# A change to a kernel

A Trainium2 kernel in Tile. Each change is traced through the code before it is run; then its result is given, and at the end why.

## The inputs

From the reference program:

~~~python
kernel_name = 'mk_adaln_d2_jaxref_r8_197e6f'
~~~

The reference program's inputs, by name, type and shape:

~~~text
L0_attn_x: float32 [16, 256, 128]
L0_attn_Wqkv: float32 [128, 384]
L0_attn_bqkv: float32 [384]
L0_attn_Wout: float32 [128, 128]
L0_attn_bout: float32 [128]
L0_attn_rel_emb: float32 [511, 8]
L0_ffn_router_w: float32 [128, 16]
L0_ffn_router_b: float32 [16]
L0_ffn_gate_up_proj: float32 [16, 128, 256]
L0_ffn_gate_up_bias: float32 [16, 256]
L0_ffn_down_proj: float32 [16, 128, 128]
L0_ffn_down_bias: float32 [16, 128]
L0_c: float32 [16, 128]
L0_wmod: float32 [128, 768]
L1_attn_Wk: float32 [128, 1024]
L1_attn_Wv: float32 [128, 1024]
L1_attn_Wo: float32 [1024, 128]
L1_attn_gate: float32 [16, 2]
L1_attn_freqs: float32 [16, 64]
L1_ffn_W_r: float32 [128, 128]
L1_ffn_W_k: float32 [128, 128]
L1_ffn_W_v: float32 [128, 128]
L1_ffn_mu_r: float32 [128]
L1_ffn_mu_k: float32 [128]
L1_c: float32 [16, 128]
L1_wmod: float32 [128, 768]
~~~

## The kernel

This version passes the check below.

~~~python
import math
from contextlib import ExitStack
import concourse.bass as bass
import concourse.tile as tile
from concourse import mybir
from concourse.bass import ts
from concourse.masks import make_identity
from concourse._compat import with_exitstack
F32 = mybir.dt.float32
AF = mybir.ActivationFunctionType
ALU = mybir.AluOpType
AX = mybir.AxisListType
ENG = mybir.EngineType
IN_ORDER = {ENG.PE, ENG.DVE, ENG.Activation, ENG.Pool}
P = 128
B, T, D = 16, 256, 128
NIT = T // P
NCH = B // 2
EPS = 1e-5
NH, DH = 16, 8
NU, NS = 2, 2
NR = NU * NS
ONES = 16
QSCALE = 1.0 / math.sqrt(DH)
NE, TOPK = 16, 4
ALPHA, LIMIT = 1.702, 7.0
GONE = -3.0e38
HD = 1024
NJ = HD // P
PHASE = 10.0
ROUND = 12582912.0
TWO_PI = 2.0 * math.pi
TWO_PI_IN = 6.283185
PI_IN = 3.1415925
TWO_PI_HI = 6.28125
TWO_PI_LO = TWO_PI - TWO_PI_HI
@with_exitstack
def tile_adaln_two_layers(ctx: ExitStack, tc: tile.TileContext, a: dict, out: bass.AP):
    nc = tc.nc
    const = ctx.enter_context(tc.tile_pool(name="const", bufs=1))
    small = ctx.enter_context(tc.tile_pool(name="small", bufs=4))
    def banks(stack):
        return [
            stack.enter_context(tc.tile_pool(name=nm, bufs=n, space=bass.MemoryType.PSUM))
            for nm, n in (("ps_s", 3), ("ps_t", 2), ("ps_m", 3))
        ]
    first = ExitStack()
    ps_s, ps_t, ps_m = banks(first)
    def load(name, shape, src):
        t = const.tile(shape, F32, tag=name, name=name)
        nc.sync.dma_start(t, src)
        return t
    ident = const.tile([P, P], F32, tag="ident", name="ident")
    make_identity(nc, ident)
    neg_half4 = const.tile([P, 4], F32, tag="neg_half4", name="neg_half4")
    nc.gpsimd.memset(neg_half4, -0.5)
    neg_half = neg_half4[:, 0:NIT]
    half_pi = const.tile([P, 1], F32, tag="half_pi", name="half_pi")
    nc.gpsimd.memset(half_pi, math.pi / 2)
    ramp = const.tile([P, NE], F32, tag="ramp", name="ramp")
    nc.gpsimd.iota(ramp, [[-1, NE]], base=NE, channel_multiplier=0, allow_small_or_imprecise_dtypes=True)
    inv_sqrt_t = const.tile([P, NIT], F32, tag="inv_sqrt_t", name="inv_sqrt_t")
    nc.gpsimd.iota(inv_sqrt_t, [[P, NIT]], base=1, channel_multiplier=1, allow_small_or_imprecise_dtypes=True)
    nc.gpsimd.tensor_tensor(inv_sqrt_t, inv_sqrt_t, neg_half, ALU.pow)
    setup = tc.tile_pool(name="setup", bufs=1)
    sp = setup.__enter__()
    def load_setup(name, shape, src):
        t = sp.tile(shape, F32, tag=name, name=name)
        nc.sync.dma_start(t, src)
        return t
    cT = [load_setup("cT0", [P, B], a["c0T"])]
    wmod = [load_setup("wmod0", [P, 6 * D], a["wmod0"])]
    cT.append(load_setup("cT1", [P, B], a["c1T"]))
    wmod.append(load_setup("wmod1", [P, 6 * D], a["wmod1"]))
    x = []
    for b in range(B):
        t = const.tile([P, NIT, D], F32, tag=f"x{b}", name=f"x{b}")
        x.append(t)
    def load_x(b):
        nc.sync.dma_start(x[b], a["x"][b].rearrange("(i p) d -> p i d", p=P))
    load_x(0)
    load_x(1)
    wq = load("wq", [P, NU, P], a["wq"])
    wk = load("wk", [P, NU, P], a["wk"])
    wv = load("wv", [P, P], a["wv"])
    bq = load("bq", [P, NR], a["bq"])
    of_head = load("of_head", [P, NS], a["of_head"])
    bk = load("bk", [P, NU], a["bk"])
    rel = load("rel", [P, T], a["rel"])
    bv_col = load("bv_col", [P, 1], a["bv"])
    wout = load("wout", [P, D], a["wout"])
    bout_bc = load("bout_bc", [P, D], a["bout"].partition_broadcast(P))
    wr = load("wr", [P, NE], a["router_w"])
    br_bc = load("br_bc", [P, NE], a["router_b"].partition_broadcast(P))
    for b in range(2, B):
        load_x(b)
    freqs = load("freqs", [P, NJ], a["freqs"])
    gates = const.tile([P, NJ, 2], F32, tag="gates", name="gates")
    by_parity = a["gate"].rearrange("(j two) c -> two j c", two=2)
    for i in range(2):
        nc.sync.dma_start(gates[i * 64 : (i + 1) * 64], by_parity[i].partition_broadcast(64))
    wr_now = load("wr_now", [P, D], a["WrT"])
    wk_now = load("wk_now", [P, D], a["WkT"])
    w_v = load("w_v", [P, D], a["WvT"])
    mu_r = load("mu_r", [P, 1], a["mu_r"])
    mu_k = load("mu_k", [P, 1], a["mu_k"])
    def gated(dst, src, tag):
        shape = list(dst.shape)
        sign = sp.tile(shape, F32, tag=f"{tag}_sign", name=f"{tag}_sign")
        nc.vector.tensor_scalar(sign, src, 0.0, 2.0, ALU.is_ge, ALU.mult)
        size = sp.tile(shape, F32, tag=f"{tag}_size", name=f"{tag}_size")
        nc.vector.scalar_tensor_tensor(size, sign, 1.0, src, ALU.subtract, ALU.mult)
        nc.vector.tensor_scalar(size, size, 0.25, None, ALU.max)
        nc.vector.scalar_tensor_tensor(dst, sign, 1.0, size, ALU.subtract, ALU.mult)
    mod, rows = [], []
    for n in range(2):
        sig = sp.tile([P, B], F32, tag=f"silu_sig{n}", name=f"silu_sig{n}")
        nc.scalar.activation(sig, cT[n], AF.Sigmoid)
        sc = sp.tile([P, B], F32, tag=f"silu{n}", name=f"silu{n}")
        nc.vector.tensor_mul(sc, cT[n], sig)
        pm = ps_m.tile([P, 6, B], F32, tag="m", name=f"pmod{n}")
        for k in range(6):
            nc.tensor.matmul(pm[:, k, :], wmod[n][:, ts(k, D)], sc, start=True, stop=True)
        m = const.tile([P, 6, B], F32, tag=f"mod{n}", name=f"mod{n}")
        nc.vector.tensor_copy(m, pm)
        for k in (1, 4):
            nc.vector.tensor_scalar(m[:, k, :], m[:, k, :], 1.0, None, ALU.add)
        mod.append(m)
        pg = ps_m.tile([B, 2, D], F32, tag="m", name=f"pgate{n}")
        for i, k in enumerate((2, 5)):
            nc.tensor.matmul(pg[:, i, :], sc, wmod[n][:, ts(k, D)], start=True, stop=True)
        g = const.tile([B, 2, D], F32, tag=f"gate_rows{n}", name=f"gate_rows{n}")
        gated(g, pg, f"gr{n}")
        rows.append(g)
    gaT1 = const.tile([P, B], F32, tag="gaT1", name="gaT1")
    gated(gaT1, mod[1][:, 2, :], "ga1")
    setup.__exit__(None, None, None)
    def spread(n, i, tag):
        dst = (const if i == 0 else late).tile([P, B, D], F32, tag=tag, name=tag)
        with tc.tile_pool(name=f"spread_{tag}", bufs=1) as pool:
            pick = pool.tile([B, B, P], F32, tag="pick", name=f"pick_{tag}")
            nc.vector.tensor_copy(pick, ident[0:B, 0:B].unsqueeze(2).to_broadcast([B, B, P]))
            for q in range(4):
                pb = ps_s.tile([P, 4, D], F32, tag="s", name=f"p_{tag}_{q}")
                for k in range(4):
                    nc.tensor.matmul(pb[:, k, :], pick[:, 4 * q + k, :], rows[n][:, i, :], start=True, stop=True)
                nc.any.tensor_copy(dst[:, 4 * q : 4 * q + 4, :], pb)
        return dst
    ga0 = spread(0, 0, "ga0")
    first.close()
    def modulated(b, n, shift, scale, dst, tag):
        stats = small.tile([P, NIT, nc.vector.BN_STATS_DIM], F32, tag="stats", name=f"stats_{tag}_{b}")
        mv = small.tile([P, NIT, nc.vector.BN_AGGR_DIM], F32, tag="mv", name=f"mv_{tag}_{b}")
        for i in range(NIT):
            nc.vector.bn_stats(stats[:, i, :], x[b][:, i, :])
            nc.vector.bn_aggr(mv[:, i, :], stats[:, i, :])
        rstd = small.tile([P, NIT], F32, tag="rstd", name=f"rstd_{tag}_{b}")
        nc.gpsimd.tensor_scalar(rstd, mv[:, :, 1], EPS, None, ALU.add)
        nc.gpsimd.tensor_tensor(rstd, rstd, neg_half, ALU.pow)
        hn = small.tile([P, NIT, D], F32, tag="hn", name=f"hn_{tag}_{b}")
        for i in range(NIT):
            nc.vector.tensor_scalar(
                hn[:, i, :], x[b][:, i, :], mv[:, i, 0:1], rstd[:, i : i + 1], ALU.subtract, ALU.mult
            )
        pt = ps_m.tile([P, NIT, P], F32, tag="m", name=f"pln_{tag}_{b}")
        for i in range(NIT):
            nc.tensor.transpose(pt[:, i, :], hn[:, i, :], ident)
        nc.scalar.activation(
            dst,
            pt.rearrange("p i t -> p (i t)"),
            AF.Identity,
            bias=mod[n][:, shift, b : b + 1],
            scale=mod[n][:, scale, b : b + 1],
        )
    with tc.tile_pool(name="moe_in", bufs=1) as moe_in:
        hT2 = [moe_in.tile([P, 2, T], F32, tag=f"hT2_{c}", name=f"hT2_{c}") for c in range(NCH)]
        def load_moe(name, shape, src):
            t = moe_in.tile(shape, F32, tag=name, name=name)
            nc.sync.dma_start(t, src)
            return t
        w_gu = load_moe("w_gu", [P, NE, 2 * D], a["gate_up"].rearrange("e h f -> h e f"))
        b_gu = load_moe("b_gu", [P, 2, NE], a["gate_up_b"])
        w_dn = load_moe("w_dn", [P, NE, D], a["down"].rearrange("e i h -> i e h"))
        b_dn = load_moe("b_dn", [NE, D], a["down_b"])
        score = [moe_in.tile([P, 4, NE], F32, tag=f"score{c}", name=f"score{c}") for c in range(NCH)]
        logit = [moe_in.tile([P, 4, NE], F32, tag=f"logit{c}", name=f"logit{c}") for c in range(NCH)]
        def route(c):
            lg = logit[c]
            shape = [P, 4, NE]
            def tl(nm):
                return small.tile(shape, F32, tag=f"rt_{nm}", name=f"rt_{nm}_{c}")
            def wide(t):
                return t.unsqueeze(2).to_broadcast(shape)
            left, top = lg, None
            for k in range(TOPK):
                if k:
                    yield "dve"
                most = small.tile([P, 4], F32, tag=f"rt_most{min(k, 1)}", name=f"rt_most_{c}_{k}")
                nc.vector.tensor_reduce(most, left, AX.X, ALU.max)
                top = top if k else most
                at = tl("at")
                nc.vector.tensor_tensor(at, left, wide(most), ALU.is_equal)
                nc.vector.tensor_tensor(at, at, ramp.unsqueeze(1).to_broadcast(shape), ALU.mult)
                first = small.tile([P, 4], F32, tag="rt_first", name=f"rt_first_{c}_{k}")
                nc.vector.tensor_reduce(first, at, AX.X, ALU.max)
                nc.vector.tensor_tensor(at, at, wide(first), ALU.is_equal)
                rest = tl("left")
                nc.vector.scalar_tensor_tensor(rest, at, GONE, left, ALU.mult, ALU.add)
                left = rest
            yield "dve"
            chosen = tl("chosen")
            nc.vector.tensor_tensor(chosen, left, lg, ALU.not_equal)
            e = tl("exp")
            nc.vector.tensor_tensor(e, lg, wide(top), ALU.subtract)
            nc.scalar.activation(e, e, AF.Exp)
            nc.vector.tensor_tensor(e, e, chosen, ALU.mult)
            total = small.tile([P, 4], F32, tag="rt_total", name=f"rt_total_{c}")
            nc.vector.tensor_reduce(total, e, AX.X, ALU.add)
            nc.vector.reciprocal(total, total)
            nc.vector.tensor_tensor(score[c], e, wide(total), ALU.mult)
        with ExitStack() as scope:
            ap = scope.enter_context(tc.tile_pool(name="attn", bufs=2))
            ap1 = scope.enter_context(tc.tile_pool(name="attn1", bufs=1))
            p_s, p_st, p_m = (
                scope.enter_context(tc.tile_pool(name=nm, bufs=n, space=bass.MemoryType.PSUM))
                for nm, n in (("pa_s", 1), ("pa_st", 1), ("pa_m", 2))
            )
            scope.enter_context(tc.manual_schedule(engines=IN_ORDER))
            v_aug = []
            for i in range(2):
                t = ap1.tile([P, 4, NH, 32], F32, tag=f"v_aug{i}", name=f"v_aug{i}")
                nc.gpsimd.memset(t, 0.0)
                nc.gpsimd.memset(t[:, :, :, DH : DH + 1], 1.0)
                v_aug.append(t)
            maxima = []
            for i in range(3):
                t = ap1.tile([P, NIT, P], F32, tag=f"maxima{i}", name=f"maxima{i}")
                nc.gpsimd.memset(t, 0.0)
                maxima.append(t)
            def bank(shape, nm):
                return p_m.tile(shape, F32, tag="m", name=nm)
            pb = bank([P, D], "pbias")
            nc.tensor.matmul(pb, bv_col.to_broadcast([P, P]), wout, start=True, stop=True)
            bias = ap1.tile([P, D], F32, tag="bias", name="bias")
            nc.vector.tensor_tensor(bias, pb, bout_bc, ALU.add)
            ga_bias = ap1.tile([P, B, D], F32, tag="ga_bias", name="ga_bias")
            nc.gpsimd.tensor_tensor(ga_bias, ga0, bias.unsqueeze(1).to_broadcast([P, B, D]), ALU.mult)
            qs, ks, outs = {}, {}, {}
            rounds = [(b, r) for b in range(B) for r in range(NR)]
            def scores(n):
                b, r = rounds[n]
                c, k = divmod(b, 2)
                s = p_s.tile([P, 4, NIT, T], F32, tag="s", name=f"s_{n}")
                for i in range(NIT):
                    for g in range(4):
                        rows_ = slice(32 * g, 32 * g + 32)
                        nc.tensor.matmul(
                            s[:, g, i, :],
                            qs[c][rows_, r, k, ts(i, P)],
                            ks[c][rows_, r // NS, k, :],
                            start=True,
                            stop=True,
                        )
                return s
            def row_maxima(n, s):
                mx = maxima[n % 3]
                nc.vector.tensor_reduce(
                    mx.rearrange("p i (g x) -> p g i x", x=32)[:, :, :, ONES], s, AX.X, ALU.max, negate=True
                )
                return mx
            def turned(n, mx):
                b, r = rounds[n]
                c, k = divmod(b, 2)
                pm = bank([P, NIT, P], f"pmx_{n}")
                for i in range(NIT):
                    nc.tensor.transpose(pm[:, i, :], mx[:, i, :], ident)
                q2 = ap.tile([P, T], F32, tag="q2", name=f"q2_{n}")
                nc.vector.tensor_tensor(q2, qs[c][:, r, k, :], pm.rearrange("p i t -> p (i t)"), ALU.add)
                return q2
            def weights(n, q2, e, half):
                b, r = rounds[n]
                c, k = divmod(b, 2)
                st = p_st.tile([P, 2, NIT, T], F32, tag="st", name=f"st_{n}_{half}")
                for i in range(NIT):
                    for g in range(2):
                        h = 2 * half + g
                        rows_ = slice(32 * h, 32 * h + 32)
                        nc.tensor.matmul(
                            st[:, g, i, :],
                            ks[c][rows_, r // NS, k, ts(i, P)],
                            q2[rows_, :],
                            start=True,
                            stop=True,
                        )
                nc.scalar.activation(e[:, 2 * half : 2 * half + 2, :, :], st, AF.Exp, scale=QSCALE)
            def values(n, e):
                b, r = rounds[n]
                c, k = divmod(b, 2)
                u, s = divmod(r, NS)
                v_cols = v_aug[c % 2].rearrange("p i h x -> p i (h x)")
                at = 256 * u + 16 * s
                po = bank([P, T], f"po_{n}")
                for i in range(NIT):
                    for g in range(4):
                        nc.tensor.matmul(
                            po[32 * g : 32 * g + 32, :],
                            v_cols[:, 2 * k + i, at + 64 * g : at + 64 * g + 32],
                            e[:, g, i, :],
                            start=(i == 0),
                            stop=(i == NIT - 1),
                        )
                if r == 0:
                    outs[b] = ap.tile([P, NU, T], F32, tag="o", name=f"o_{b}")
                o = outs[b][:, u, :]
                if s == 0:
                    nc.scalar.copy(o, po)
                else:
                    nc.vector.tensor_tensor(o, o, po, ALU.add)
            def normalized(c, tag):
                stats = small.tile([P, 4, nc.vector.BN_STATS_DIM], F32, tag="stats", name=f"stats_{tag}_{c}")
                mv = small.tile([P, 4, nc.vector.BN_AGGR_DIM], F32, tag="mv", name=f"mv_{tag}_{c}")
                rstd = small.tile([P, 4], F32, tag="rstd", name=f"rstd_{tag}_{c}")
                hn = ap.tile([P, 4, D], F32, tag="hn4", name=f"hn_{tag}_{c}")
                for k in range(2):
                    for i in range(2 * k, 2 * k + 2):
                        nc.vector.bn_stats(stats[:, i, :], x[2 * c + k][:, i % 2, :])
                        nc.vector.bn_aggr(mv[:, i, :], stats[:, i, :])
                    half = rstd[:, 2 * k : 2 * k + 2]
                    nc.gpsimd.tensor_scalar(half, mv[:, 2 * k : 2 * k + 2, 1], EPS, None, ALU.add)
                    nc.gpsimd.tensor_tensor(half, half, neg_half, ALU.pow)
                    for i in range(2 * k, 2 * k + 2):
                        nc.gpsimd.tensor_scalar(
                            hn[:, i, :],
                            x[2 * c + k][:, i % 2, :],
                            mv[:, i, 0:1],
                            rstd[:, i : i + 1],
                            ALU.subtract,
                            ALU.mult,
                        )
                    yield "dve"
                return hn
            def scaled(c, hn, shift, scale, dst, tag):
                pt = bank([P, 4, P], f"pln_{tag}_{c}")
                for i in range(4):
                    nc.tensor.transpose(pt[:, i, :], hn[:, i, :], ident)
                for k in range(2):
                    b = 2 * c + k
                    nc.scalar.activation(
                        dst[:, k, :],
                        pt[:, 2 * k : 2 * k + 2, :].rearrange("p i t -> p (i t)"),
                        AF.Identity,
                        bias=mod[0][:, shift, b : b + 1],
                        scale=mod[0][:, scale, b : b + 1],
                    )
            def project(c):
                hn = yield from normalized(c, "a0")
                yield "mid"
                hT = ap.tile([P, 2, T], F32, tag="hT", name=f"hT_{c}")
                h2 = hT.rearrange("p k t -> p (k t)")
                scaled(c, hn, 0, 1, hT, "a0")
                qx = ap.tile([P, NR, 2, T], F32, tag="qx", name=f"qx_{c}")
                kx = ap.tile([P, NU, 2, T], F32, tag="kx", name=f"kx_{c}")
                for u in range(NU):
                    yield "mid"
                    pq = bank([P, 2, T], f"pq_{c}_{u}")
                    nc.tensor.matmul(pq, wq[:, u, :], h2, start=True, stop=True)
                    for s in range(NS):
                        r = NS * u + s
                        nc.scalar.activation(
                            qx[:, r, :, :], pq, AF.Identity, bias=bq[:, r : r + 1], scale=of_head[:, s : s + 1]
                        )
                    yield "end"
                    pk = bank([P, 2, T], f"pk_{c}_{u}")
                    nc.tensor.matmul(pk, wk[:, u, :], h2, start=True, stop=True)
                    yield "take"
                    nc.vector.scalar_tensor_tensor(
                        kx[:, u, :, :],
                        pk,
                        bk[:, u : u + 1],
                        rel.unsqueeze(1).to_broadcast([P, 2, T]),
                        ALU.add,
                        ALU.add,
                    )
                yield "mid"
                pv = bank([P, 4, D], f"pv_{c}")
                for i in range(4):
                    nc.tensor.matmul(pv[:, i, :], h2[:, ts(i, P)], wv, start=True, stop=True)
                nc.scalar.copy(v_aug[c % 2][:, :, :, 0:DH], pv.rearrange("p i (h d) -> p i h d", d=DH))
                qs[c], ks[c] = qx, kx
            def attn_end(b):
                o = outs.pop(b)
                yield "end"
                pt = bank([P, NIT, NU, P], f"pot_{b}")
                for i in range(NIT):
                    for u in range(NU):
                        nc.tensor.transpose(pt[:, i, u, :], o[:, u, ts(i, P)], ident)
                yield "take"
                heads_ = pt.rearrange("p i u (h x) -> p i (u h) x", x=16)
                inv = small.tile([P, NIT, NH], F32, tag="inv", name=f"inv_{b}")
                nc.vector.reciprocal(inv, heads_[:, :, :, DH])
                on = ap.tile([P, NIT, NH, DH], F32, tag="heads", name=f"heads_{b}")
                nc.vector.tensor_tensor(
                    on, heads_[:, :, :, 0:DH], inv.unsqueeze(3).to_broadcast([P, NIT, NH, DH]), ALU.mult
                )
                yield "mid"
                pu = bank([P, NIT, P], f"pu_{b}")
                for i in range(NIT):
                    nc.tensor.transpose(pu[:, i, :], on[:, i, :, :].rearrange("p h d -> p (h d)"), ident)
                oT = ap.tile([P, NIT, P], F32, tag="oT", name=f"oT_{b}")
                nc.scalar.copy(oT, pu)
                yield "end"
                py = bank([P, NIT, D], f"py_{b}")
                for i in range(NIT):
                    nc.tensor.matmul(py[:, i, :], oT[:, i, :], wout, start=True, stop=True)
                yield "take"
                y = ap.tile([P, NIT, D], F32, tag="y", name=f"y_{b}")
                wide = [P, NIT, D]
                nc.vector.tensor_tensor(y, py, ga0[:, b, :].unsqueeze(1).to_broadcast(wide), ALU.mult)
                nc.gpsimd.tensor_tensor(x[b], x[b], ga_bias[:, b, :].unsqueeze(1).to_broadcast(wide), ALU.add)
                nc.gpsimd.tensor_tensor(x[b], x[b], y, ALU.add)
            def chunk_end(c):
                yield from attn_end(2 * c + 1)
                yield "dve"
                hn = yield from normalized(c, "f0")
                yield "mid"
                scaled(c, hn, 3, 4, hT2[c], "f0")
                yield "end"
                pl = bank([P, 4, NE], f"pl_{c}")
                h2 = hT2[c].rearrange("p k t -> p (k t)")
                for i in range(4):
                    nc.tensor.matmul(pl[:, i, :], h2[:, ts(i, P)], wr, start=True, stop=True)
                yield "take"
                nc.vector.tensor_tensor(logit[c], pl, br_bc.unsqueeze(1).to_broadcast([P, 4, NE]), ALU.add)
                yield from route(c)
            tasks = []
            def start(steps, first=False):
                t = [next(steps), steps]
                tasks.insert(0, t) if first else tasks.append(t)
            def take_step(place, all_of_them=False):
                for t in list(tasks):
                    if t[0] == place:
                        t[0] = next(t[1], None)
                        if t[0] is None:
                            tasks.remove(t)
                        if not all_of_them:
                            return
            start(project(0))
            while tasks:
                for place in ("dve", "mid", "end", "take"):
                    take_step(place)
            mxs, es = {}, {}
            for n in range(len(rounds) + 2):
                if n < len(rounds) and n % (2 * NR) == 0 and rounds[n][0] + 2 < B:
                    start(project(rounds[n][0] // 2 + 1), first=True)
                now = 1 <= n <= len(rounds)
                if now:
                    q2 = turned(n - 1, mxs.pop(n - 1))
                if n < len(rounds):
                    s = scores(n)
                take_step("take", True)
                take_step("dve")
                if n < len(rounds):
                    mxs[n] = row_maxima(n, s)
                if now:
                    es[n - 1] = ap.tile([P, 4, NIT, T], F32, tag="exp", name=f"exp_{n - 1}")
                    weights(n - 1, q2, es[n - 1], 0)
                if n >= 2:
                    values(n - 2, es.pop(n - 2))
                take_step("mid")
                if now:
                    weights(n - 1, q2, es[n - 1], 1)
                if n >= 2 and rounds[n - 2][1] == NR - 1:
                    b = rounds[n - 2][0]
                    start(chunk_end(b // 2) if b % 2 else attn_end(b))
                take_step("end")
            while tasks:
                for place in ("take", "dve", "mid", "end"):
                    take_step(place, place == "take")
        ps_s, ps_t, ps_m = banks(ctx)
        late = ctx.enter_context(tc.tile_pool(name="late", bufs=1, side="right"))
        def load_late(name, shape, src):
            t = late.tile(shape, F32, tag=name, name=name)
            nc.sync.dma_start(t, src)
            return t
        w_k1 = load_late("w_k1", [P, HD], a["Wk"])
        w_v1 = load_late("w_v1", [P, HD], a["Wv"])
        w_assoc = load_late("w_assoc", [P, NJ, D], a["Wo"].rearrange("(j p) f -> p j f", p=P))
        keep = late.tile([P, 4, T], F32, tag="keep", name="keep")
        nc.gpsimd.memset(keep, 1.0)
        nc.gpsimd.memset(keep[:, :, 0:1], 0.0)
        gb0 = spread(0, 1, "gb0")
        with tc.tile_pool(name="moe", bufs=2) as mp, tc.tile_pool(name="moe3", bufs=3) as mp3:
            for c in range(NCH):
                psc = ps_m.tile([NE, 4, P], F32, tag="m", name=f"psc_{c}")
                for i in range(4):
                    nc.tensor.transpose(psc[:, i, :], score[c][:, i, :], ident)
                scT = mp.tile([NE, 4, P], F32, tag="scT", name=f"scT_{c}")
                nc.vector.tensor_copy(scT, psc)
                pb = ps_m.tile([P, 4, D], F32, tag="m", name=f"pbias_{c}")
                for i in range(4):
                    nc.tensor.matmul(pb[:, i, :], scT[:, i, :], b_dn, start=True, stop=True)
                acc = mp.tile([P, 4, D], F32, tag="acc", name=f"acc_{c}")
                nc.vector.tensor_copy(acc, pb)
                h2 = hT2[c].rearrange("p k t -> p (k t)")
                prev = None
                def down(e, act):
                    pd = ps_t.tile([P, 4, D], F32, tag="t", name=f"pd_{c}_{e}")
                    for i in range(4):
                        nc.tensor.matmul(pd[:, i, :], act[:, ts(i, P)], w_dn[:, e, :], start=True, stop=True)
                    for i in range(4):
                        nc.vector.scalar_tensor_tensor(
                            acc[:, i, :], pd[:, i, :], score[c][:, i, e : e + 1], acc[:, i, :], ALU.mult, ALU.add
                        )
                for e in range(NE):
                    pg = ps_s.tile([P, 512], F32, tag="s", name=f"pg_{c}_{e}")
                    nc.tensor.matmul(pg, w_gu[:, e, 0 : 2 * D : 2], h2, start=True, stop=True)
                    pu = ps_s.tile([P, 512], F32, tag="s", name=f"pup_{c}_{e}")
                    nc.tensor.matmul(pu, w_gu[:, e, 1 : 2 * D : 2], h2, start=True, stop=True)
                    g = mp3.tile([P, 512], F32, tag="g", name=f"g_{c}_{e}")
                    nc.vector.tensor_scalar(g, pg, b_gu[:, 0, e : e + 1], LIMIT, ALU.add, ALU.min)
                    u = mp3.tile([P, 512], F32, tag="u", name=f"u_{c}_{e}")
                    nc.scalar.activation(u, pu, AF.Identity, bias=b_gu[:, 1, e : e + 1])
                    sg = mp3.tile([P, 512], F32, tag="sg", name=f"sg_{c}_{e}")
                    nc.scalar.activation(sg, g, AF.Sigmoid, scale=ALPHA)
                    nc.gpsimd.tensor_scalar(u, u, LIMIT, -LIMIT, ALU.min, ALU.max)
                    nc.gpsimd.tensor_tensor(sg, g, sg, ALU.mult)
                    act = mp3.tile([P, 512], F32, tag="act", name=f"act_{c}_{e}")
                    nc.vector.scalar_tensor_tensor(act, u, 1.0, sg, ALU.add, ALU.mult)
                    if prev is not None:
                        down(*prev)
                    prev = (e, act)
                down(*prev)
                for k in range(2):
                    b = 2 * c + k
                    part = acc[:, 2 * k : 2 * k + 2, :]
                    nc.gpsimd.tensor_tensor(
                        part, part, gb0[:, b, :].unsqueeze(1).to_broadcast([P, NIT, D]), ALU.mult
                    )
                    nc.gpsimd.tensor_tensor(x[b], x[b], part, ALU.add)
    gb1 = spread(1, 1, "gb1")
    w_pos = late.tile([P, NJ, D], F32, tag="w_pos", name="w_pos")
    for j in range(NJ):
        nc.vector.tensor_scalar(w_pos[:, j, :], w_assoc[:, j, :], gates[:, j, 0:1], None, ALU.mult)
        nc.vector.tensor_scalar(w_assoc[:, j, :], w_assoc[:, j, :], gates[:, j, 1:2], None, ALU.mult)
    before = []
    for nm, w, mu in (("r", wr_now, mu_r), ("k", wk_now, mu_k)):
        rest = const.tile([P, 1], F32, tag=f"rest_{nm}", name=f"rest_{nm}")
        nc.vector.tensor_scalar(rest, mu, -1.0, 1.0, ALU.mult, ALU.add)
        t = const.tile([P, D], F32, tag=f"w{nm}_before", name=f"w{nm}_before")
        nc.vector.tensor_scalar(t, w, rest, None, ALU.mult)
        nc.vector.tensor_scalar(w, w, mu, None, ALU.mult)
        before.append(t)
    wr_before, wk_before = before
    rotor = late.tile([P, NJ, 2, T], F32, tag="rotor", name="rotor")
    with tc.tile_pool(name="phases", bufs=1) as sp:
        times = sp.tile([P, T], F32, tag="times", name="times")
        nc.gpsimd.iota(times, [[1, T]], base=0, channel_multiplier=0, allow_small_or_imprecise_dtypes=True)
        for h in range(2):
            theta = sp.tile([P, 4, T], F32, tag="theta", name=f"theta{h}")
            for k in range(4):
                nc.vector.tensor_scalar(theta[:, k, :], times, freqs[:, 4 * h + k : 4 * h + k + 1], None, ALU.mult)
            turns = sp.tile([P, 4, T], F32, tag="turns", name=f"turns{h}")
            nc.vector.tensor_scalar(turns, theta, 1.0 / TWO_PI, ROUND, ALU.mult, ALU.add)
            nc.vector.tensor_scalar(turns, turns, ROUND, None, ALU.subtract)
            for part in (TWO_PI_HI, TWO_PI_LO):
                nc.vector.scalar_tensor_tensor(theta, turns, -part, theta, ALU.mult, ALU.add)
            nc.vector.tensor_scalar(theta, theta, PI_IN, -PI_IN, ALU.min, ALU.max)
            nc.scalar.activation(rotor[:, 4 * h : 4 * h + 4, 1, :], theta, AF.Sin)
            nc.scalar.activation(turns, theta, AF.Abs)
            nc.scalar.activation(rotor[:, 4 * h : 4 * h + 4, 0, :], turns, AF.Sin, bias=half_pi, scale=-1.0)
    with tc.tile_pool(name="holo", bufs=2) as hp, tc.tile_pool(name="holo1", bufs=1) as hp1:
        phasor = []
        for i in range(2):
            t = hp1.tile([P, 2, 2, T + 1], F32, tag=f"phasor{i}", name=f"phasor{i}")
            nc.gpsimd.memset(t[:, :, :, 0:1], 0.0)
            phasor.append(t)
        def tokens(c):
            hT = hp.tile([P, 2, T], F32, tag="hT3", name=f"hT3_{c}")
            for k in range(2):
                modulated(2 * c + k, 1, 0, 1, hT[:, k, :], "a1")
            return hT
        both = [P, 2, 2, T]
        nxt = tokens(0)
        pend = None
        def out_project(j, m_pos, m_assoc, po):
            for i, (w, m) in enumerate(((w_pos, m_pos), (w_assoc, m_assoc))):
                for k in range(2):
                    nc.tensor.matmul(
                        po,
                        w[:, j, :],
                        m[:, k, :, :].rearrange("p k t -> p (k t)"),
                        start=(j == 0 and i == 0 and k == 0),
                        stop=(j == NJ - 1 and i == 1 and k == 1),
                    )
        def holo_end(c, po):
            o = hp.tile([P, 2, T], F32, tag="oT3", name=f"oT3_{c}")
            for k in range(2):
                b = 2 * c + k
                nc.scalar.activation(o[:, k, :], po[:, ts(k, T)], AF.Identity, scale=gaT1[:, b : b + 1])
            pt = ps_m.tile([P, 2, NIT, D], F32, tag="m", name=f"pho_{c}")
            for k in range(2):
                for i in range(NIT):
                    nc.tensor.transpose(pt[:, k, i, :], o[:, k, ts(i, P)], ident)
            for k in range(2):
                b = 2 * c + k
                for i in range(NIT):
                    nc.vector.scalar_tensor_tensor(
                        x[b][:, i, :], pt[:, k, i, :], inv_sqrt_t[:, i : i + 1], x[b][:, i, :], ALU.mult, ALU.add
                    )
        for c in range(NCH):
            hT = nxt.rearrange("p k t -> p (k t)")
            po = ps_t.tile([P, 2 * T], F32, tag="t", name=f"pout_{c}")
            for j in range(NJ):
                pk = ps_s.tile([P, 2 * T], F32, tag="s", name=f"pk1_{c}_{j}")
                nc.tensor.matmul(pk, w_k1[:, ts(j, P)], hT, start=True, stop=True)
                pv = ps_s.tile([P, 2 * T], F32, tag="s", name=f"pv1_{c}_{j}")
                nc.tensor.matmul(pv, w_v1[:, ts(j, P)], hT, start=True, stop=True)
                turn = hp.tile([P, 2, T], F32, tag="turn", name=f"turn_{c}_{j}")
                nc.scalar.activation(turn.rearrange("p k t -> p (k t)"), pk, AF.Copy, scale=PHASE / TWO_PI)
                whole = hp.tile([P, 2, T], F32, tag="whole", name=f"whole_{c}_{j}")
                nc.vector.tensor_scalar(whole, turn, ROUND, ROUND, ALU.add, ALU.subtract)
                nc.gpsimd.tensor_tensor(turn, turn, whole, ALU.subtract)
                off = hp.tile([P, 2, T], F32, tag="off", name=f"off_{c}_{j}")
                nc.scalar.activation(off, turn, AF.Abs)
                cs = phasor[(c * NJ + j) % 2]
                nc.scalar.activation(cs[:, 0, :, 1:], off, AF.Sin, bias=half_pi, scale=-TWO_PI_IN)
                nc.scalar.activation(cs[:, 1, :, 1:], turn, AF.Sin, scale=TWO_PI_IN)
                v = hp.tile([P, 2, T], F32, tag="v", name=f"v_{c}_{j}")
                nc.scalar.copy(v.rearrange("p k t -> p (k t)"), pv)
                v2 = v.unsqueeze(1).to_broadcast(both)
                rot = rotor[:, j, :, :].unsqueeze(2).to_broadcast(both)
                res = []
                for nm, bind, probe in (
                    ("pos", rot, rot),
                    ("assoc", cs[:, :, :, 0:T], cs[:, :, :, 1:]),
                ):
                    bound = hp.tile(both, F32, tag=f"bound_{nm}", name=f"bound_{nm}_{c}_{j}")
                    nc.gpsimd.tensor_tensor(bound, v2, bind, ALU.mult)
                    mem = hp.tile(both, F32, tag=f"mem_{nm}", name=f"mem_{nm}_{c}_{j}")
                    nc.vector.tensor_tensor_scan(
                        mem.rearrange("p s k t -> p (s k t)"),
                        keep.rearrange("p s t -> p (s t)"),
                        bound.rearrange("p s k t -> p (s k t)"),
                        0.0,
                        ALU.mult,
                        ALU.add,
                    )
                    nc.vector.tensor_tensor(mem, mem, probe, ALU.mult)
                    res.append(mem)
                if pend is not None:
                    out_project(*pend)
                    if pend[0] == NJ - 1:
                        holo_end(c - 1, pend[3])
                pend = (j, res[0], res[1], po)
                if j == 3 and c + 1 < NCH:
                    nxt = tokens(c + 1)
        out_project(*pend)
        holo_end(NCH - 1, pend[3])
    with tc.tile_pool(name="mix", bufs=2) as xp, tc.tile_pool(name="mix1", bufs=1) as xp1:
        shifted = []
        for i in range(2):
            t = xp1.tile([P, 2, T + 1], F32, tag=f"shifted{i}", name=f"shifted{i}")
            nc.gpsimd.memset(t[:, :, 0:1], 0.0)
            shifted.append(t)
        for c in range(NCH):
            hz = shifted[c % 2]
            for k in range(2):
                modulated(2 * c + k, 1, 3, 4, hz[:, k, 1:], "f1")
            pk = ps_s.tile([P, 2, T], F32, tag="s", name=f"pk2_{c}")
            nc.tensor.matmul(pk, wk_now, hz[:, :, 1:], start=True, stop=False)
            nc.tensor.matmul(pk, wk_before, hz[:, :, 0:T], start=False, stop=True)
            pr = ps_t.tile([P, 2, NIT, D], F32, tag="t", name=f"pr2_{c}")
            for k in range(2):
                for i in range(NIT):
                    nc.tensor.matmul(
                        pr[:, k, i, :], hz[:, k, 1 + i * P : 1 + i * P + P], wr_now, start=True, stop=False
                    )
                    nc.tensor.matmul(pr[:, k, i, :], hz[:, k, i * P : i * P + P], wr_before, start=False, stop=True)
            ka = xp.tile([P, 2, T], F32, tag="ka", name=f"ka_{c}")
            nc.scalar.activation(ka, pk, AF.Relu)
            nc.gpsimd.tensor_tensor(ka, ka, ka, ALU.mult)
            r = xp.tile([P, 2, NIT, D], F32, tag="r", name=f"r_{c}")
            nc.scalar.activation(r, pr, AF.Sigmoid)
            pv = ps_m.tile([P, 2, NIT, D], F32, tag="m", name=f"pv2_{c}")
            for k in range(2):
                for i in range(NIT):
                    nc.tensor.matmul(pv[:, k, i, :], ka[:, k, ts(i, P)], w_v, start=True, stop=True)
            y = xp.tile([P, 2, NIT, D], F32, tag="y2", name=f"y2_{c}")
            nc.vector.tensor_tensor(y, pv, r, ALU.mult)
            for k in range(2):
                b = 2 * c + k
                nc.gpsimd.tensor_tensor(
                    y[:, k], y[:, k], gb1[:, b, :].unsqueeze(1).to_broadcast([P, NIT, D]), ALU.mult
                )
                nc.vector.tensor_tensor(y[:, k], y[:, k], x[b], ALU.add)
                nc.sync.dma_start(out[b].rearrange("(i p) d -> p i d", p=P), y[:, k])
def _layout(inputs):
    import numpy as np
    g = {k: np.asarray(v) for k, v in inputs.items()}
    f = np.float32
    def at_heads(v):
        o = np.zeros(v.shape[:-1] + (NU, 4, 32), f)
        v = v.reshape(v.shape[:-1] + (NU, NS, 4, DH))
        for s in range(NS):
            o[..., :, :, s * DH : (s + 1) * DH] = v[..., :, s, :, :]
        return o
    of_head = np.zeros((4, 32, NS), f)
    for s in range(NS):
        of_head[:, s * DH : (s + 1) * DH, s] = 1.0
    def paired(v):
        return v.reshape(v.shape[:-1] + (NU, NS, 4, DH)).swapaxes(-3, -2).reshape(v.shape)
    wqkv, bqkv = g["L0_attn_Wqkv"], g["L0_attn_bqkv"]
    bq = at_heads(bqkv[:D])
    bq = np.stack([np.where(of_head[None, :, :, s] > 0, bq, f(0)) for s in range(NS)], 1)
    bk = at_heads(bqkv[D : 2 * D])
    bk[..., ONES] = 1.0
    rel = np.zeros((4, 32, T), f)
    for s in range(NS):
        rel[:, s * DH : (s + 1) * DH, 1:] = g["L0_attn_rel_emb"][: T - 1].T[None]
    a = {
        "c0T": g["L0_c"].T,
        "wmod0": g["L0_wmod"],
        "x": g["L0_attn_x"],
        "wq": at_heads(wqkv[:, :D]).reshape(D, NU, P),
        "wk": at_heads(wqkv[:, D : 2 * D]).reshape(D, NU, P),
        "wv": paired(wqkv[:, 2 * D :]),
        "bq": bq.reshape(NR, P).T,
        "bk": bk.reshape(NU, P).T,
        "of_head": of_head.reshape(P, NS),
        "rel": rel.reshape(P, T),
        "bv": paired(bqkv[2 * D :])[:, None],
        "wout": paired(g["L0_attn_Wout"].T).T,
        "bout": g["L0_attn_bout"],
        "router_w": g["L0_ffn_router_w"],
        "router_b": g["L0_ffn_router_b"],
        "c1T": g["L1_c"].T,
        "wmod1": g["L1_wmod"],
        "freqs": g["L1_attn_freqs"].reshape(NJ, P).T,
        "gate_up": g["L0_ffn_gate_up_proj"],
        "gate_up_b": g["L0_ffn_gate_up_bias"].reshape(NE, D, 2).transpose(1, 2, 0),
        "down": g["L0_ffn_down_proj"],
        "down_b": g["L0_ffn_down_bias"],
        "Wk": g["L1_attn_Wk"],
        "Wv": g["L1_attn_Wv"],
        "Wo": g["L1_attn_Wo"],
        "gate": g["L1_attn_gate"],
        "WrT": g["L1_ffn_W_r"].T,
        "WkT": g["L1_ffn_W_k"].T,
        "WvT": g["L1_ffn_W_v"].T,
        "mu_r": g["L1_ffn_mu_r"][:, None],
        "mu_k": g["L1_ffn_mu_k"][:, None],
    }
    return {k: np.ascontiguousarray(v) for k, v in a.items()}
def kernel(**inputs):
    import concourse.bacc as _bacc
    import concourse.tile as _tile
    from concourse import mybir as _mybir
    from concourse.bass_utils import run_bass_kernel_spmd as _run
    nc = _bacc.Bacc("TRN2", target_bir_lowering=False, num_devices=1)
    arrays, args = {}, {}
    for name, v in _layout(inputs).items():
        arrays[f"in_{name}_dram"] = v
        args[name] = nc.dram_tensor(
            f"in_{name}_dram", v.shape, _mybir.dt.from_np(v.dtype), kind="ExternalInput"
        ).ap()
    out = nc.dram_tensor("out_0_dram", (B, T, D), F32, kind="ExternalOutput").ap()
    with _tile.TileContext(nc) as tc:
        tile_adaln_two_layers(tc, args, out)
    r = _run(nc, [arrays], core_ids=[0])
    return r.results[0]["out_0_dram"]
~~~

## The check

Each version is built for the chip and then run in the instruction-level simulator with its race detector on. The run must end, and the outputs must be finite and agree with the reference within bounds. A version can fail by a data race, a semaphore race, a deadlock, NaN or inf, wrong values, a read of memory that it has not written, or a refusal by the build. The simulator fills memory that was never written with NaN and refuses most reads of bytes that still belong to an earlier tile. Tile gives a tile its slot at its first write; tiles of one tag take their slots in the order in which the code first writes them, while other ready work may be reordered; a deadlock over slots is found when the kernel is built.

## Change 1, to the kernel above

~~~diff
--- before.py
+++ after.py
@@ -22,6 +22,7 @@
 NR = NU * NS
 ONES = 16
 QSCALE = 1.0 / math.sqrt(DH)
+ROUTED = (3, 6, 7)
 NE, TOPK = 16, 4
 ALPHA, LIMIT = 1.702, 7.0
 GONE = -3.0e38
@@ -182,26 +183,31 @@
         b_gu = load_moe("b_gu", [P, 2, NE], a["gate_up_b"])
         w_dn = load_moe("w_dn", [P, NE, D], a["down"].rearrange("e i h -> i e h"))
         b_dn = load_moe("b_dn", [NE, D], a["down_b"])
-        score = [moe_in.tile([P, 4, NE], F32, tag=f"score{c}", name=f"score{c}") for c in range(NCH)]
-        logit = [moe_in.tile([P, 4, NE], F32, tag=f"logit{c}", name=f"logit{c}") for c in range(NCH)]
+        logits = moe_in.tile([P, 4 * NCH, NE], F32, tag="logits", name="logits")
+        scores_of = moe_in.tile([P, 4 * NCH, NE], F32, tag="scores", name="scores")
+        score = [scores_of[:, 4 * c : 4 * c + 4, :] for c in range(NCH)]
+        logit = [logits[:, 4 * c : 4 * c + 4, :] for c in range(NCH)]
         def route(c):
-            lg = logit[c]
-            shape = [P, 4, NE]
+            m = 4 * (c - ROUTED[ROUTED.index(c) - 1] if c != ROUTED[0] else c + 1)
+            lg = logits[:, 4 * c + 4 - m : 4 * c + 4, :]
+            shape = [P, m, NE]
             def tl(nm):
-                return small.tile(shape, F32, tag=f"rt_{nm}", name=f"rt_{nm}_{c}")
+                return rt.tile([P, 16, NE], F32, tag=f"rt_{nm}", name=f"rt_{nm}_{c}")[:, 0:m, :]
+            def tl1(nm, k=0):
+                return rt.tile([P, 16], F32, tag=f"rt_{nm}", name=f"rt_{nm}_{c}_{k}")[:, 0:m]
             def wide(t):
                 return t.unsqueeze(2).to_broadcast(shape)
             left, top = lg, None
             for k in range(TOPK):
                 if k:
                     yield "dve"
-                most = small.tile([P, 4], F32, tag=f"rt_most{min(k, 1)}", name=f"rt_most_{c}_{k}")
+                most = tl1(f"most{min(k, 1)}", k)
                 nc.vector.tensor_reduce(most, left, AX.X, ALU.max)
                 top = top if k else most
                 at = tl("at")
                 nc.vector.tensor_tensor(at, left, wide(most), ALU.is_equal)
                 nc.vector.tensor_tensor(at, at, ramp.unsqueeze(1).to_broadcast(shape), ALU.mult)
-                first = small.tile([P, 4], F32, tag="rt_first", name=f"rt_first_{c}_{k}")
+                first = tl1("first", k)
                 nc.vector.tensor_reduce(first, at, AX.X, ALU.max)
                 nc.vector.tensor_tensor(at, at, wide(first), ALU.is_equal)
                 rest = tl("left")
@@ -214,17 +220,15 @@
             nc.vector.tensor_tensor(e, lg, wide(top), ALU.subtract)
             nc.scalar.activation(e, e, AF.Exp)
             nc.vector.tensor_tensor(e, e, chosen, ALU.mult)
-            total = small.tile([P, 4], F32, tag="rt_total", name=f"rt_total_{c}")
+            total = tl1("total")
             nc.vector.tensor_reduce(total, e, AX.X, ALU.add)
             nc.vector.reciprocal(total, total)
-            nc.vector.tensor_tensor(score[c], e, wide(total), ALU.mult)
+            nc.vector.tensor_tensor(scores_of[:, 4 * c + 4 - m : 4 * c + 4, :], e, wide(total), ALU.mult)
         with ExitStack() as scope:
             ap = scope.enter_context(tc.tile_pool(name="attn", bufs=2))
             ap1 = scope.enter_context(tc.tile_pool(name="attn1", bufs=1))
-            p_s, p_st, p_m = (
-                scope.enter_context(tc.tile_pool(name=nm, bufs=n, space=bass.MemoryType.PSUM))
-                for nm, n in (("pa_s", 1), ("pa_st", 1), ("pa_m", 2))
-            )
+            rt = scope.enter_context(tc.tile_pool(name="route", bufs=2))
+            p_m = scope.enter_context(tc.tile_pool(name="pa_m", bufs=8, space=bass.MemoryType.PSUM))
             scope.enter_context(tc.manual_schedule(engines=IN_ORDER))
             v_aug = []
             for i in range(2):
@@ -250,12 +254,12 @@
             def scores(n):
                 b, r = rounds[n]
                 c, k = divmod(b, 2)
-                s = p_s.tile([P, 4, NIT, T], F32, tag="s", name=f"s_{n}")
+                s = [bank([P, NIT, T], f"s_{n}_{g}") for g in range(4)]
                 for i in range(NIT):
                     for g in range(4):
                         rows_ = slice(32 * g, 32 * g + 32)
                         nc.tensor.matmul(
-                            s[:, g, i, :],
+                            s[g][:, i, :],
                             qs[c][rows_, r, k, ts(i, P)],
                             ks[c][rows_, r // NS, k, :],
                             start=True,
@@ -264,9 +268,8 @@
                 return s
             def row_maxima(n, s):
                 mx = maxima[n % 3]
-                nc.vector.tensor_reduce(
-                    mx.rearrange("p i (g x) -> p g i x", x=32)[:, :, :, ONES], s, AX.X, ALU.max, negate=True
-                )
+                for g in range(4):
+                    nc.vector.tensor_reduce(mx[:, :, 32 * g + ONES], s[g], AX.X, ALU.max, negate=True)
                 return mx
             def turned(n, mx):
                 b, r = rounds[n]
@@ -277,22 +280,24 @@
                 q2 = ap.tile([P, T], F32, tag="q2", name=f"q2_{n}")
                 nc.vector.tensor_tensor(q2, qs[c][:, r, k, :], pm.rearrange("p i t -> p (i t)"), ALU.add)
                 return q2
-            def weights(n, q2, e, half):
+            def weights(n, q2):
                 b, r = rounds[n]
                 c, k = divmod(b, 2)
-                st = p_st.tile([P, 2, NIT, T], F32, tag="st", name=f"st_{n}_{half}")
-                for i in range(NIT):
-                    for g in range(2):
-                        h = 2 * half + g
-                        rows_ = slice(32 * h, 32 * h + 32)
+                e = ap.tile([P, 4, NIT, T], F32, tag="exp", name=f"exp_{n}")
+                st = [bank([P, NIT, T], f"st_{n}_{g}") for g in range(4)]
+                for i in range(NIT):
+                    for g in range(4):
+                        rows_ = slice(32 * g, 32 * g + 32)
                         nc.tensor.matmul(
-                            st[:, g, i, :],
+                            st[g][:, i, :],
                             ks[c][rows_, r // NS, k, ts(i, P)],
                             q2[rows_, :],
                             start=True,
                             stop=True,
                         )
-                nc.scalar.activation(e[:, 2 * half : 2 * half + 2, :, :], st, AF.Exp, scale=QSCALE)
+                for g in range(4):
+                    nc.scalar.activation(e[:, g, :, :], st[g], AF.Exp, scale=QSCALE)
+                return e
             def values(n, e):
                 b, r = rounds[n]
                 c, k = divmod(b, 2)
@@ -315,7 +320,9 @@
                 if s == 0:
                     nc.scalar.copy(o, po)
                 else:
-                    nc.vector.tensor_tensor(o, o, po, ALU.add)
+                    upper = ap.tile([P, T], F32, tag="upper", name=f"upper_{n}")
+                    nc.scalar.copy(upper, po)
+                    nc.gpsimd.tensor_tensor(o, o, upper, ALU.add)
             def normalized(c, tag):
                 stats = small.tile([P, 4, nc.vector.BN_STATS_DIM], F32, tag="stats", name=f"stats_{tag}_{c}")
                 mv = small.tile([P, 4, nc.vector.BN_AGGR_DIM], F32, tag="mv", name=f"mv_{tag}_{c}")
@@ -389,6 +396,7 @@
                 qs[c], ks[c] = qx, kx
             def attn_end(b):
                 o = outs.pop(b)
+                yield "dve"
                 yield "end"
                 pt = bank([P, NIT, NU, P], f"pot_{b}")
                 for i in range(NIT):
@@ -431,7 +439,8 @@
                     nc.tensor.matmul(pl[:, i, :], h2[:, ts(i, P)], wr, start=True, stop=True)
                 yield "take"
                 nc.vector.tensor_tensor(logit[c], pl, br_bc.unsqueeze(1).to_broadcast([P, 4, NE]), ALU.add)
-                yield from route(c)
+                if c in ROUTED:
+                    yield from route(c)
             tasks = []
             def start(steps, first=False):
                 t = [next(steps), steps]
@@ -448,31 +457,28 @@
             while tasks:
                 for place in ("dve", "mid", "end", "take"):
                     take_step(place)
-            mxs, es = {}, {}
+            q2s, es = {}, {}
             for n in range(len(rounds) + 2):
-                if n < len(rounds) and n % (2 * NR) == 0 and rounds[n][0] + 2 < B:
-                    start(project(rounds[n][0] // 2 + 1), first=True)
-                now = 1 <= n <= len(rounds)
-                if now:
-                    q2 = turned(n - 1, mxs.pop(n - 1))
                 if n < len(rounds):
+                    if n % (2 * NR) == 0 and rounds[n][0] + 2 < B:
+                        start(project(rounds[n][0] // 2 + 1), first=True)
                     s = scores(n)
-                take_step("take", True)
-                take_step("dve")
-                if n < len(rounds):
-                    mxs[n] = row_maxima(n, s)
-                if now:
-                    es[n - 1] = ap.tile([P, 4, NIT, T], F32, tag="exp", name=f"exp_{n - 1}")
-                    weights(n - 1, q2, es[n - 1], 0)
+                    take_step("dve")
+                    mx = row_maxima(n, s)
+                else:
+                    take_step("dve")
+                if 1 <= n <= len(rounds):
+                    es[n - 1] = weights(n - 1, q2s.pop(n - 1))
                 if n >= 2:
                     values(n - 2, es.pop(n - 2))
+                    b, r = rounds[n - 2]
+                    if r == NR - 1:
+                        start(chunk_end(b // 2) if b % 2 else attn_end(b))
                 take_step("mid")
-                if now:
-                    weights(n - 1, q2, es[n - 1], 1)
-                if n >= 2 and rounds[n - 2][1] == NR - 1:
-                    b = rounds[n - 2][0]
-                    start(chunk_end(b // 2) if b % 2 else attn_end(b))
                 take_step("end")
+                take_step("take", True)
+                if n < len(rounds):
+                    q2s[n] = turned(n, mx)
             while tasks:
                 for place in ("take", "dve", "mid", "end"):
                     take_step(place, place == "take")
~~~

### Trace

1. Hunks in the diff's order.
- `ROUTED = (3, 6, 7)` is a new constant.
- `logits` and `scores_of`, both [128, 32, 16], replace eight tiles each. `score[c]` and `logit[c]` become slices of them.
- `route(c)` covers m rows out of those tiles. Its scratch moves to pool `route` (bufs=2).
- The PSUM pools `pa_s`, `pa_st` and `pa_m` become one `pa_m` with bufs=8, tag `m`.
- `scores` and `weights` take four one-bank tiles each. `row_maxima` does four reductions, and `weights` allocates `exp` itself.
- `values` for s=1 copies to a new tile `upper` on ScalarE, and GpSimd adds it to `o`.
- `attn_end` gains `yield "dve"` before its first `yield "end"`.
- `chunk_end` routes only for c in ROUTED.
- The main loop is reordered: scores, dve, maxima, weights, values, start, mid, end, take, turned.

2. Which rows does route take? For c=3, `c + 1` gives m=16, rows 0:16. For c=6, index 1 gives 4*(6-3)=12, rows 16:28. For c=7, 4*(7-6)=4, rows 28:32. All 32 rows are covered once, and each `logit[c]` is written in its own `chunk_end` before its group's route if the tasks stay in list order. Scratch [P,16,NE] holds m up to 16. Nothing is wrong there.

3. Do eight banks suffice? A [P, NIT, T] fp32 tile is 2*256*4 = 2048 bytes, one bank, and eight fill PSUM after `first.close()`. In program order: `scores` holds 4; `row_maxima` reads them all; `weights` holds 4, read by the four Exp; `po` holds 1, read by `nc.scalar.copy`; mid holds 1, read inside its step; end holds at most 1, read by the take of the same iteration; `turned` holds 1. The live count never passes 4 or 5, so the banks do not block. The four row tiles now write four different banks, which suits the Trainium skill's PSUM page: different row tiles may not write one bank at the same time.

4. Operand legality: `upper` is SBUF, so the GpSimd add sees no PSUM, as the PSUM page requires. `mx[:, :, 32*g + ONES]` is [P, 2], matching a reduction of [P, 2, 256] over X. No issue.

5. `exp` has two slots. In iteration n `weights(n-1)` writes exp n-1 while exp n-2 is live; exp n-3 was read by `values(n-3)` in iteration n-1. `q2` n is made at the end of n and read in n+1. Both fit in two.

6. Does project(c+1) finish before `scores(8c+8)`? It is inserted first. n=8c: k=0 in `start`, k=1 in the dve step. 8c+1: dve to mid, then scaled. 8c+2: pq0, pk0, kx0. 8c+3: pq1, pk1, kx1. 8c+4: pv, done. So `qs[c+1]` exists by 8c+4. Reuse of `kx` from c-1 comes at 8c+2, after `weights(8c-1)` in iteration 8c. That closes.

7. Now tag `o`, in pool `attn` with bufs=2. `outs[b]` is first written by `nc.scalar.copy(o, po)` in `values(4b)`, iteration 4b+2. Its last reader is the `pot` transposes in `attn_end(b)`. So o[b+2], first written in iteration 4b+10, needs `pot_b` earlier in program order. The engines are held to that order by `tc.manual_schedule(engines=IN_ORDER)`. Does the added `yield "dve"` keep this? `take_step("dve")` advances only the first task at that place.

8. First trips. n=0..4: project(1). n=5: attn_end(0) starts, at "dve". n=6: dve to "end", pot_0, take. n=7: pu_0, py_0, take, finished. o[0] is free well before iteration 10.

9. n=8: project(2) takes k=0 and k=1. n=9: project to mid; chunk_end(0) starts, at "dve". n=10: chunk_end(0) goes to "end", but project is first in the list and takes the end steps of n=10 and n=11. n=12: project finishes at mid; chunk_end(0) does pot_1. o[3] is written first in iteration 14, so o[1] is free in time.

10. n=13: attn_end(2) starts and is appended at "dve"; then chunk_end(0) does pu_1, py_1 and its take, ending at `yield "dve"`. Tasks: [chunk_end(0) dve, attn_end(2) dve].
- n=14: the dve step goes to chunk_end(0), `normalized` k=0. `values(12)` writes o[3].
- n=15: the dve step goes to chunk_end(0), k=1, still at "dve".
- n=16: project(3) is inserted first, runs k=0, and the dve step runs its k=1.
- n=17: the dve step goes to project(3), to "mid". chunk_end(1) is appended.
- n=18: the dve step goes to chunk_end(0), to "mid". Then `values(16)` with r == 0 allocates o_4 and `nc.scalar.copy(o, po)` writes it.

attn_end(2) has not moved. o_2 still awaits `pot_2`, and o_3 still awaits `pot_3`. Both slots are taken.

11. When would `pot_2` come? n=19: the dve step moves attn_end(2) to "end", but project(3) takes the end step of 19. n=20: project finishes at mid, and the end step emits `pot_2`. Could PE reach it while ScalarE waits in the copy of iteration 18? ScalarE is in order, so the Exp of `weights(18)`, issued in iteration 19, is behind the blocked copy. In iteration 20 PE must issue `values(18)`, which reads exp 18, before `pot_2`. PE waits for ScalarE, ScalarE waits for o_2's slot, and that waits for `pot_2` behind PE's wait. The cycle is closed.

12. Could o_4 avoid the wait? The tag has only two slots, and both have unread contents whose readers come later in program order. All four compute engines are named in IN_ORDER, so `pot_2` may not be pulled forward.

13. Remaining: SBUF grows by a few KiB (`upper` 2 KiB, `route` about 8 KiB, less about 4 KiB from `small`). The large tags (x 16, moe_in about 45, attn about 62, attn1 about 28, ga0 8) leave wide room below about 208 KiB. `upper` is read by GpSimd before reuse two rounds on, without a cycle.

14. Forecast: the extra "dve" place lets chunk_end(0) and project(3) starve attn_end(2) through iteration 18, so a third `o` is needed from two slots. This is certain on every schedule with in-order engines, and the build should report it as a deadlock over slots before any value is computed.

Verdict before the run: it deadlocks (chance of passing: 4 in 100).

### Result

The version deadlocked.

~~~text
DeadlockException: Deadlock detected!
Tile o_4_1442 (needed by I-1443, InstTensorCopy from kernel.py::321) is waiting for a slot of tag 'o' of pool 'attn' (bufs=2); all of that tag's slots are held by o_2_957, o_3_1207.
Tile pk_3_1_1505 (needed by I-1506, InstMatmult from kernel.py::381) is waiting for a slot of tag 'm' of pool 'pa_m' (bufs=8); all of that tag's slots are held by po_16_1433, po_17_1489, pq_3_0_1444, pq_3_1_1501, st_18_0_1473, st_18_1_1474, st_18_2_1475, st_18_3_1476.
If the tiles on a line above must be live at the same time, raise bufs= for their tag or give some of them another tag.
  line 773, in kernel: with _tile.TileContext(nc) as tc:
~~~

## Trying a fix

Steps 10 and 11 found it: `o_4` waits while `o_2` and `o_3` hold both slots of tag `o`; the eight `pa_m` holders, `st_18` among them, queue behind. The added `yield "dve"` in `attn_end` starves `pot_2`; dropping that line suffices.

~~~diff
--- before.py
+++ after.py
@@ -397,5 +397,4 @@
             def attn_end(b):
                 o = outs.pop(b)
-                yield "dve"
                 yield "end"
                 pt = bank([P, NIT, NU, P], f"pot_{b}")
~~~

Recounted without the line, `pot_2` comes in iteration 14 and `pot_3` in 17, before `o_4` in 18 and `o_5` in 22. Later `pot` steps come at 23, 25, 31, 33, up to 58 for `pot_13`, each at least two iterations early. `hn4` never needs three slots, each chunk normalizes after both `x` updates, and routes 6 and 7 do not overlap. Eight banks still suffice. A fault hidden past the build is the remaining risk. Chance of passing: 90 in 100.

The patched version passed the check.

The pass confirms that the deadlock is gone and that nothing it hid fails the check; the patched version was not run on a chip. The patch cures the fault: it moves the reader of `o` ahead of the write that needs its slot. It gives up the extra stage of the change between `values` and the `pot` transposes. A third slot for tag `o` was not tried.

## Why change 1 failed

A slot is free only after its tile's last reader, and where each engine runs in order, that reader's engine must be able to reach it without waiting for work queued behind the write that needs the slot. The message shows the first half; `tc.manual_schedule(engines=IN_ORDER)` sets the second. Before the change, `attn_end` went straight to `"end"`, so no `"dve"` queue lay between the last write of `o` and its transposes.

On a chip. The build stops while the instructions are being ordered, so no program exists and nothing reaches a chip.

The trace in hindsight. Steps 8 to 12 decided it, and the schedule they count for n=13 to 20 recounts correctly.

Step 7 is too strict in "needs `pot_b` earlier in program order": each engine keeps only its own order, and the message shows `po_17` and `st_18` already placed past the blocked copy. A later `pot_b` would do if PE could reach it, which is what step 11 asks.

Step 3 is false in "so the banks do not block": once ScalarE stops, all 8 banks are held and `pk_3_1` waits for one.

Step 11 is false in placing PE's stop at "In iteration 20 PE must issue `values(18)`": PE already stops in iteration 19, at `pk_3_1`, for a bank. The cycle and its origin stand.

Step 13 is false in "reuse two rounds on": `upper` is written once every two rounds in two slots, so a slot is reused four rounds on.

No step rested on left-out lines.

To carry over. When a task in a one-step-per-iteration scheduler gains an extra stage, count which task wins that stage in each iteration, and check that the last read of a tile still precedes in code order the write that needs its slot, or that the reading engine can reach it without waiting for work queued behind that write. Where engines run in order, count the PSUM banks that fill behind the blocked one as well.
